# A change to a kernel

A Trainium2 kernel in Tile for eight cores. Each change is traced through the code before it is run; then its result is given, and at the end why.

## The inputs

From the reference program:

~~~python
kernel_name = 'mk_adaln_d1_jaxref_r8_bed3bb'
_drawn_inputs = setup_float32
def setup_float32(seed: int=0):
    np.random.seed(seed)
    _w = jnp.asarray
    def _L0_attn_setup():
        import math
        import jax, jax.numpy as jnp
        import numpy as np
        B, S, D, H = (2, 256, 128, 16)
        HD = D // H
        key = jax.random.key(0)
        k1, k2, k3 = jax.random.split(key, 3)
        h = jax.random.normal(k1, (B, S, D), dtype=jnp.float32)
        Wqvk = jax.random.normal(k2, (D, 3 * D), dtype=jnp.float32) * (1.0 / math.sqrt(D))
        Wo = jax.random.normal(k3, (D, D), dtype=jnp.float32) * (1.0 / math.sqrt(D))
        return {'h': h, 'Wqvk': Wqvk, 'Wo': Wo}
    _L0_attn_in = _L0_attn_setup()
    def _L0_ffn_setup():
        import jax, jax.numpy as jnp
        import numpy as np
        B, S, D = (2, 256, 128)
        E, H, K = (8, 704, 2)
        N_RESERVED = 4
        key = jax.random.key(0)
        ks = jax.random.split(key, 5)
        scale = 0.02
        x = jax.random.normal(ks[0], (B, S, D), dtype=jnp.float32)
        gate_w = jax.random.normal(ks[1], (E, D), dtype=jnp.float32) * scale
        w1 = jax.random.normal(ks[2], (E, D, H), dtype=jnp.float32) * scale
        w3 = jax.random.normal(ks[3], (E, D, H), dtype=jnp.float32) * scale
        w2 = jax.random.normal(ks[4], (E, H, D), dtype=jnp.float32) * scale
        return {'x': x, 'gate_w': gate_w, 'w1': w1, 'w2': w2, 'w3': w3}
    _L0_ffn_in = _L0_ffn_setup()
    _L0_c = _w((lambda *s: np.random.randn(*s).astype(np.float32) * 0.05)(8, 128))
    _L0_wmod = _w((lambda *s: np.random.randn(*s).astype(np.float32) * 0.05)(128, 6 * 128) * 128 ** (-0.5))
    _d = {'L0_attn_h': _L0_attn_in['h'], 'L0_attn_Wqvk': _L0_attn_in['Wqvk'], 'L0_attn_Wo': _L0_attn_in['Wo'], 'L0_ffn_gate_w': _L0_ffn_in['gate_w'], 'L0_ffn_w1': _L0_ffn_in['w1'], 'L0_ffn_w2': _L0_ffn_in['w2'], 'L0_ffn_w3': _L0_ffn_in['w3'], 'L0_c': _L0_c, 'L0_wmod': _L0_wmod}
    _x0 = _d['L0_attn_h']
    _d['L0_attn_h'] = jax.random.normal(jax.random.fold_in(jax.random.key(0), 1), (8, 256, 128), dtype=_x0.dtype)
    del _x0
    return _d
def setup_float32(seed=0):
    import zlib
    import numpy as np
    out = dict(_drawn_inputs(seed))
    spreads = {}
    factors = {'L0_ffn_gate_w': 8.0, 'L0_ffn_w1': 8.0, 'L0_ffn_w2': 8.0, 'L0_ffn_w3': 8.0}
    for name, (base, spread) in spreads.items():
        noise = np.random.default_rng([zlib.crc32(name.encode()), seed]).standard_normal(out[name].shape)
        drawn = base * np.exp(spread * noise) if base else spread * noise
        out[name] = jnp.asarray(drawn.astype(out[name].dtype))
    for name, factor in factors.items():
        out[name] = (out[name] * factor).astype(out[name].dtype)
    return out
def setup_inputs():
    return {k: jnp.asarray(v).astype(jnp.bfloat16) for k, v in setup_float32(0).items()}
~~~

## The kernel

This version passes the check below.

~~~python
from contextlib import ExitStack
import numpy as np
from concourse import mybir, bass
CORES = ("core_a", "core_b", "hbm")
BF = mybir.dt.bfloat16
F32 = mybir.dt.float32
ALU = mybir.AluOpType
ACTF = mybir.ActivationFunctionType
X = mybir.AxisListType.X
E, H, NCH = 4, 704, 22
SCALE = 128.0 ** -0.5
def input_shard_spec():
    return {"L0_attn_h": (CORES, None, None), "L0_c": (CORES, None)}
def bc(ap, axis, n):
    ap = ap.unsqueeze(axis)
    shape = list(ap.shape)
    shape[axis] = n
    return ap.to_broadcast(shape)
def kernel(tc, ins, outs):
    nc = tc.nc
    out = outs[0]
    x, Wqvk, Wo = ins["L0_attn_h"], ins["L0_attn_Wqvk"], ins["L0_attn_Wo"]
    gw, w1, w2, w3 = ins["L0_ffn_gate_w"], ins["L0_ffn_w1"], ins["L0_ffn_w2"], ins["L0_ffn_w3"]
    c, wmod = ins["L0_c"], ins["L0_wmod"]
    V, S, G, T = nc.vector, nc.scalar, nc.gpsimd, nc.tensor
    with tc.sbuf_pool(name="sb", bufs=1) as sb, tc.psum_pool(name="ps", bufs=1) as ps, ExitStack() as ctx:
        _n = [0]
        def t_(shape, dt=BF, name=None):
            return sb.tile(shape, dt, name=name)
        def tmp(shape, dt=F32):
            _n[0] += 1
            return sb.tile(shape, dt, name=f"tmp{_n[0]}")
        BANK = dict(sA=0, sB=2, sC=4, o=6, m=7, b1=7, b2=4, b3=5, b4=6)
        def p_(tag, shape, dt=F32):
            _n[0] += 1
            bank = BANK[tag] if isinstance(tag, str) else tag
            return ps.tile(shape, dt, name=f"ps{_n[0]}", offset=2048 * bank)
        xs = t_([128, 2, 128], BF, "xs")
        ccol = t_([128, 1], BF, "ccol")
        wm = t_([128, 768], BF, "wm")
        wq = t_([128, 384], BF, "wq")
        wo = t_([128, 128], BF, "wo")
        gwb = t_([128, 4], BF, "gwb")
        w1s = t_([128, E, H], BF, "w1s")
        w3s = t_([128, E, H], BF, "w3s")
        w2s = t_([128, NCH, 128], BF, "w2s")
        every = [t_([128, 8, 128], BF, f"every{i}") for i in range(4)]
        lasts = [t_([64, 8, 128], BF, f"last{i}") for i in range(2)]
        flag = t_([1, 8], F32, "flag")
        flags = t_([1, 8, 8], F32, "flags")
        anyf = t_([1, 1], mybir.dt.int32, "anyf")
        idb = t_([128, 128], BF, "idb")
        idf = tmp([128, 128])
        msk = t_([128, 128], BF, "msk")
        wqm = t_([128, 4, 128], BF, "wqm")
        vaug = t_([128, 2, 16, 9], BF, "vaug")
        half = tmp([128, 1])
        w2g = t_([128, NCH + 2, 128], BF, "w2g")
        w1f = w1s[:].rearrange("p e h -> p (e h)")
        w3f = w3s[:].rearrange("p e h -> p (e h)")
        ET = mybir.EngineType
        with tc.manual_schedule(engines={ET.PE, ET.DVE, ET.Activation, ET.Pool, ET.SP}), \
                tc.collective(replica_groups=[list(range(8))], shared_outs=[e[:] for e in every + lasts] + [flags[:]], sems=7) as cc:
            nc.sync.dma_start(out=xs[:, 0, :], in_=x[0, 0:128, :])
            nc.scalar.dma_start(out=ccol[:], in_=c.rearrange("o d -> d o"))
            nc.sync.dma_start(out=wm[:], in_=wmod[:, :])
            nc.sync.dma_start(out=xs[:, 1, :], in_=x[0, 128:256, :])
            nc.sync.dma_start(out=wq[:], in_=Wqvk[:, :])
            nc.sync.dma_start(out=wo[:], in_=Wo[:, :])
            nc.sync.dma_start(out=gwb[:], in_=gw[0:4, :].rearrange("e d -> d e"))
            w2v = w2[0:4].rearrange("e h d -> (e h) d").rearrange("(c p) d -> p c d", p=128)
            nc.sync.dma_start(out=w2s[:, 0:11, :], in_=w2v[:, 0:11, :])
            nc.sync.dma_start(out=w2s[:, 11:22, :], in_=w2v[:, 11:22, :])
            nc.sync.dma_start(out=w1s[:], in_=w1[0:4].rearrange("e d h -> d e h"))
            nc.sync.dma_start(out=w3s[:], in_=w3[0:4].rearrange("e d h -> d e h"))
            S.preload_act_table_set("exp_and_others")
            zt = t_([128, 512], BF, "zt")
            V.memset(zt[:], 0.0)
            V.memset(idb[:], 1.0)
            V.memset(msk[:], 0.0)
            V.memset(half[:], -0.5)
            sts = [tmp([128, 9]) for _ in range(4)]
            for st in sts:
                V.memset(st[:, 6:8], 0.0)
                V.memset(st[:, 8:9], 128 * 1e-5)
            for e in range(E):
                V.memset(w2g[0:64, 6 * e, :] if e % 2 else w2g[64:128, 6 * e + 5, :], 0.0)
            V.memset(wqm[:], 0.0)
            V.memset(vaug[:, :, :, 8:9], 1.0)
            G.affine_select(idb[:], idb[:], [[1, 128]], ALU.is_equal, 0.0, base=0, channel_multiplier=-1)
            G.affine_select(msk[:], msk[:], [[1, 128]], ALU.is_ge, -1.0e30, base=0, channel_multiplier=-1)
            G.tensor_copy(idf[:], idb[:])
            def ln_stats(k, src):
                mv, rs = tmp([128, 2]), tmp([128, 1])
                V.bn_stats(sts[k][:, 0:6], src)
                V.bn_aggr(mv[:], sts[k][:])
                G.tensor_tensor(rs[:], mv[:, 1:2], half[:], ALU.pow)
                return mv, rs
            def premask(s_p, ggs=(0, 1)):
                for gg in ggs:
                    T.matmul(s_p[:, gg, :], lhsT=idb[:], rhs=bc(msk[:], 1, 4), start=True, stop=False)
            def warm(ap, n=1):
                for _ in range(n):
                    T.matmul(ap, lhsT=zt[:, 0:128], rhs=zt[:, 0:ap.shape[-1]], start=True, stop=True)
            sA, sB = p_("sA", [128, 2, 512]), p_("sB", [128, 2, 512])
            warm(sA[:, 0, :], 3)
            premask(sA)
            premask(sB, (0,))
            def b_(k, shape, dt=F32):
                return p_(f"b{k}", shape, dt)
            ln1 = [None, None]
            ln1[0] = ln_stats(0, xs[:, 0, :])
            th, sc = tmp([128, 1]), tmp([128, 1])
            S.activation(th[:], ccol[:], ACTF.Tanh, scale=0.5)
            V.scalar_tensor_tensor(sc[:], th[:], 1.0, ccol[:], ALU.add, ALU.mult)
            s3 = t_([128, 3], BF, "s3")
            r1, r2 = tmp([128, 1]), tmp([128, 1])
            st1, mv1, rs1 = sts[1], tmp([128, 2]), tmp([128, 1])
            V.tensor_copy(s3[:, 0:1], sc[:])
            V.tensor_tensor(r1[:], sc[:], s3[:, 0:1], ALU.subtract)
            ln1[1] = (mv1, rs1)
            mcol_p = b_(1, [128, 4])
            wrm = b_(4, [128, 512])
            warm(wrm[:, 0:128], 1)
            for k, j in enumerate((1, 4, 0, 3)):
                T.matmul(mcol_p[:, k:k + 1], lhsT=wm[:, j * 128:(j + 1) * 128], rhs=s3[:, 0:1], start=True, stop=True)
            for j in range(4):
                S.copy(wqm[:].rearrange("p j (g jj e) -> p j g jj e", g=4, jj=4)[:, j, :, j, :],
                       wq[:, 0:128].rearrange("p (g jj e) -> p g jj e", g=4, jj=4)[:, :, j, :])
            mcol = tmp([128, 4])
            def stats1():
                V.bn_stats(st1[:, 0:6], xs[:, 1, :])
            def aggr1():
                V.bn_aggr(mv1[:], st1[:])
                G.tensor_tensor(rs1[:], mv1[:, 1:2], half[:], ALU.pow)
            CA, CB, SA, SB = (mcol[:, k:k + 1] for k in range(4))
            hT, kT, qm, xns, hps = [], [], [], [], []
            for i in range(2):
                xns.append(t_([128, 128], BF, f"xn{i}"))
                hps.append(None)
                hT.append(t_([128, 128], BF, f"hT{i}"))
                qm.append(t_([128, 4, 128], BF, f"qm{i}"))
                kT.append(t_([128, 128], BF, f"kT{i}"))
            def xnorm(i):
                mv, rs = ln1[i]
                V.tensor_scalar(xns[i][:], xs[:, i, :], mv[:, 0:1], rs[:], ALU.subtract, ALU.mult)
                hps[i] = b_(2, [128, 128], BF)
                T.transpose(hps[i][:], xns[i][:], idb[:])
            warm(wrm[:, 0:256], 1)
            xnorm(0)
            stats1()
            premask(sB, (1,))
            V.tensor_scalar(mcol[:, 0:2], mcol_p[:, 0:2], 0.5, 1.0, ALU.mult, ALU.add)
            V.tensor_scalar(mcol[:, 2:4], mcol_p[:, 2:4], 0.5, None, ALU.mult)
            aggr1()
            V.tensor_scalar(hT[0][:], hps[0][:], CA, SA, ALU.mult, ALU.add)
            V.tensor_copy(s3[:, 1:2], r1[:])
            V.tensor_tensor(r2[:], r1[:], s3[:, 1:2], ALU.subtract)
            k0 = b_(1, [128, 128])
            T.matmul(k0[:], lhsT=wq[:, 256:384], rhs=hT[0][:], start=True, stop=True)
            qa, qb = b_(3, [128, 256]), b_(4, [128, 256])
            for j in range(4):
                T.matmul((qa, qb)[j // 2][:, j % 2 * 128:j % 2 * 128 + 128], lhsT=wqm[:, j, :], rhs=hT[0][:], start=True, stop=True)
            V.tensor_copy(s3[:, 2:3], r2[:])
            xnorm(1)
            S.copy(kT[0][:], k0[:])
            V.tensor_copy(qm[0][:, 0:2, :].rearrange("p j s -> p (j s)"), qa[:])
            S.copy(qm[0][:, 2:4, :].rearrange("p j s -> p (j s)"), qb[:])
            gB_p = p_("m", [128, 2, 128])
            for k in range(3):
                T.matmul(gB_p[:], lhsT=s3[:, k:k + 1].to_broadcast([128, 128]),
                         rhs=wm[:].rearrange("p (a b d) -> p a b d", a=2, b=3)[:, :, 2, :],
                         start=(k == 0), stop=(k == 2))
            S.activation(hT[1][:], hps[1][:], ACTF.Identity, scale=CA, bias=SA)
            sg, ab, gB = tmp([128, 2, 128]), tmp([128, 2, 128]), t_([128, 2, 128], BF, "gB")
            V.tensor_scalar(sg[:], gB_p[:], 0.0, 0.5, ALU.is_ge, ALU.subtract)
            P = {}
            def score_mm(s_p, i, tt, gp, masked):
                for gg in range(2):
                    g = 2 * gp + gg
                    T.matmul(s_p[:, gg, :], lhsT=kT[tt][32 * g:32 * g + 32, :],
                             rhs=qm[i][32 * g:32 * g + 32].rearrange("p j s -> p (j s)"), start=not masked, stop=True)
            def expo(s_p, i, tt, gp):
                pt = t_([128, 8, 128], BF, f"P{i}{tt}{gp}")
                S.activation(pt[:].rearrange("p h s -> p (h s)"), s_p[:].rearrange("p a b -> p (a b)"), ACTF.Exp, scale=SCALE)
                P[(i, tt, gp)] = pt
            def av(o_p, i, gp):
                tts = [0] if i == 0 else [1, 0]
                for k in range(8):
                    h = 8 * gp + k
                    for n, tt in enumerate(tts):
                        T.matmul(o_p[:, h, :], lhsT=P[(i, tt, gp)][:, k, :], rhs=vaug[:, tt, h, :],
                                 start=(n == 0), stop=(n == len(tts) - 1))
            rds, ops, pt, lgp, gst, acc, ypt, cntp = {}, {}, {}, {}, {}, {}, {}, {}
            ons, oTs, x2, lns, xn2s, h2, h2f, los, cws = {}, {}, {}, {}, {}, {}, {}, {}, {}
            def rd(i):
                rds[i] = tmp([128, 16])
                V.reciprocal(rds[i][:], ops[i][:, :, 8])
            def on(i):
                ons[i] = t_([128, 16, 8], BF, f"on{i}")
                V.tensor_tensor(ons[i][:], ops[i][:, :, 0:8], bc(rds[i][:], 2, 8), ALU.mult)
            def mid_T(i, bank):
                pt[i] = p_(bank, [128, 128], BF)
                T.transpose(pt[i][:], ons[i][:].rearrange("p h e -> p (h e)"), idb[:])
            def mid_oT(i, alt=False):
                oTs[i] = t_([128, 128], BF, f"oT{i}")
                (S.copy if alt else V.tensor_copy)(oTs[i][:], pt[i][:])
            def mid_wo(i, bank):
                pt[i] = p_(bank, [128, 128])
                T.matmul(pt[i][:], lhsT=oTs[i][:], rhs=wog[:], start=True, stop=True)
            def mid_x2(i):
                acc[i] = x2[i] = tmp([128, 128])
                V.tensor_tensor(x2[i][:], pt[i][:], xs[:, i, :], ALU.add)
            def mid_bn(i):
                V.bn_stats(sts[2 + i][:, 0:6], x2[i][:])
            def mid_ag(i):
                lns[i] = tmp([128, 2]), tmp([128, 1])
                V.bn_aggr(lns[i][0][:], sts[2 + i][:])
            def mid_rs(i):
                G.tensor_tensor(lns[i][1][:], lns[i][0][:, 1:2], half[:], ALU.pow)
            def mid_xn(i, alt=False):
                mv, rs = lns[i]
                xn2s[i] = tmp([128, 128])
                (G if alt else V).tensor_scalar(xn2s[i][:], acc[i][:], mv[:, 0:1], rs[:], ALU.subtract, ALU.mult)
            def mid_hT(i, bank):
                pt[i] = p_(bank, [128, 128])
                T.transpose(pt[i][:], xn2s[i][:], idf[:])
            def affine(dst, src, act):
                if act:
                    S.activation(dst, src, ACTF.Identity, scale=CB, bias=SB)
                else:
                    V.tensor_scalar(dst, src, CB, SB, ALU.mult, ALU.add)
            def mid_h2(i, alt=False):
                h2[i] = t_([128, 128], BF, f"h2{i}")
                affine(h2[i][:], pt[i][:], alt)
            def mid_h2f(i, alt=False):
                h2f[i] = tmp([128, 128])
                affine(h2f[i][:], pt[i][:], not alt)
            def g_lo(i, alt=False):
                los[i] = t_([128, 128], BF, f"lo{i}")
                (V if alt else G).tensor_tensor(los[i][:], h2f[i][:], h2[i][:], ALU.subtract)
            def g_lg(i, bank):
                lgp[i] = p_(bank, [128, 4])
                T.matmul(lgp[i][:], lhsT=h2[i][:], rhs=gwb[:], start=True, stop=False)
                T.matmul(lgp[i][:], lhsT=los[i][:], rhs=gwb[:], start=False, stop=True)
            def g_lc(i, alt=False):
                (S.copy if alt else V.tensor_copy)(lgs[i][:, 0:4], lgp[i][:])
                gst[i] = [tmp([128, 8]), tmp([128, 1]), tmp([128, 4]), tmp([128, 4]), tmp([128, 4])]
                cws[i] = tmp([128, 4])
            def g_mx(i):
                V.max(gst[i][0][:], lgs[i][:])
            def g_a(i):
                m8, hs = gst[i][:2]
                G.tensor_tensor(hs[:], m8[:, 0:1], m8[:, 1:2], ALU.add)
            def g_b(i):
                G.tensor_scalar(gst[i][2][:], lgs[i][:, 0:4], 2.0, gst[i][1][:], ALU.mult, ALU.subtract)
            def g_c(i):
                G.tensor_scalar(gst[i][4][:], lgs[i][:, 0:4], gst[i][0][:, 1:2], 0.5, ALU.is_ge, ALU.mult)
            def g_th(i):
                S.activation(gst[i][3][:], gst[i][2][:], ACTF.Tanh, scale=0.5)
            def g_d(i):
                G.tensor_scalar(gst[i][3][:], gst[i][3][:], 1.0, None, ALU.add)
            def g_e(i):
                G.tensor_tensor(cws[i][:], gst[i][3][:], gst[i][4][:], ALU.mult)
            bads = {}
            cks = {}
            def ck(i):
                cks[i] = tmp([128, 16])
                V.tensor_scalar(cks[i][:], rds[i][:], 1.0e30, None, ALU.min)
            def ckb(i):
                ne, bads[i] = tmp([128, 16]), t_([128, 1], BF, f"bad{i}")
                V.scalar_tensor_tensor(ne[:], rds[i][:], 1.0e-30, cks[i][:], ALU.max, ALU.not_equal, accum_out=bads[i][:])
            def count_bad(bank):
                cntp[0] = p_(bank, [1, 1])
                for i in range(2):
                    T.matmul(cntp[0][:], lhsT=bads[i][:], rhs=onef[:], start=i == 0, stop=i == 1)
            def set_flag():
                S.activation(flag[:], cntp[0][:].to_broadcast([1, 8]), ACTF.Sign)
            def share_flag():
                inc = cc.remote_dma_broadcast_einops(flags[:], flag[:], remote_sem=cc.sems[4], repeat="R p f -> S p R f")
                cc.wait_inc(cc.sems[4], inc, acquire=[flags[:]])
            def any_flag():
                V.tensor_reduce(anyf[:], flags[:, :, 0], axis=X, op=ALU.max)
            def load_flag():
                return nc.values_load(anyf[0:1, 0:1], engines=[ET.PE, ET.DVE, ET.Activation, ET.Pool, ET.SP], min_val=0, max_val=1,
                                      skip_runtime_bounds_check_because="the flag is the maximum of signs of counts, 0 or 1")
            fix = {}
            def exact(i):
                fix[i] = t_([128, 128], BF, f"fix{i}")
                T_, nh = 128 * (i + 1), 4 // (i + 1)
                oall = tmp([128, 16, 9])
                S.preload_act_table_set("exp_and_others")
                for h0 in range(0, 16, nh):
                    g = h0 // 4
                    s_p = p_("o", [128, nh, T_])
                    for k in range(nh):
                        j = (h0 + k) % 4
                        for tt in range(i + 1):
                            dst = s_p[:, k, tt * 128:(tt + 1) * 128]
                            if tt == i:
                                T.matmul(dst, lhsT=msk[:], rhs=idb[:], start=True, stop=False)
                            T.matmul(dst, lhsT=qm[i][32 * g:32 * g + 32, j, :], rhs=kT[tt][32 * g:32 * g + 32, :],
                                     start=tt != i, stop=True)
                    nm = sb.tile([128, nh], F32, name=f"nm{i}{h0}", tag=f"nm{i}", bufs=1)
                    V.tensor_reduce(nm[:], s_p[:], axis=X, op=ALU.max, negate=True)
                    V.tensor_scalar(nm[:], nm[:], SCALE, None, ALU.mult)
                    pn = sb.tile([128, nh, T_], BF, name=f"pn{i}{h0}", tag=f"pn{i}", bufs=1)
                    for k in range(nh):
                        S.activation(pn[:, k, :], s_p[:, k, :], ACTF.Exp, bias=nm[:, k:k + 1], scale=SCALE)
                    pT_p = p_("m", [128, nh, T_], BF)
                    for k in range(nh):
                        for tt in range(i + 1):
                            T.transpose(pT_p[:, k, tt * 128:(tt + 1) * 128], pn[:, k, tt * 128:(tt + 1) * 128], idb[:])
                    pT = sb.tile([128, nh, T_], BF, name=f"pT{i}{h0}", tag=f"pT{i}", bufs=1)
                    V.tensor_copy(pT[:], pT_p[:])
                    ov = p_("m", [128, nh, 9])
                    for k in range(nh):
                        for tt in range(i + 1):
                            T.matmul(ov[:, k, :], lhsT=pT[:, k, tt * 128:(tt + 1) * 128], rhs=vaug[:, tt, h0 + k, :],
                                     start=tt == 0, stop=tt == i)
                    V.tensor_copy(oall[:, h0:h0 + nh, :], ov[:])
                S.preload_act_table_set("silu_and_others")
                rd = tmp([128, 16])
                V.reciprocal(rd[:], oall[:, :, 8])
                on = t_([128, 16, 8], BF, f"onx{i}")
                V.tensor_tensor(on[:], oall[:, :, 0:8], bc(rd[:], 2, 8), ALU.mult)
                oT_p = p_("m", [128, 128], BF)
                T.transpose(oT_p[:], on[:].rearrange("p h e -> p (h e)"), idb[:])
                oT = t_([128, 128], BF, f"oTx{i}")
                V.tensor_copy(oT[:], oT_p[:])
                wo_p = p_("m", [128, 128])
                T.matmul(wo_p[:], lhsT=oT[:], rhs=wog[:], start=True, stop=True)
                x2x = tmp([128, 128])
                V.tensor_tensor(x2x[:], wo_p[:], xs[:, i, :], ALU.add)
                mv, rs = ln_stats(2 + i, x2x[:])
                xn = tmp([128, 128])
                V.tensor_scalar(xn[:], x2x[:], mv[:, 0:1], rs[:], ALU.subtract, ALU.mult)
                hp = p_("m", [128, 128])
                T.transpose(hp[:], xn[:], idf[:])
                hb, hf = t_([128, 128], BF, f"h2x{i}"), tmp([128, 128])
                V.tensor_scalar(hb[:], hp[:], CB, SB, ALU.mult, ALU.add)
                V.tensor_scalar(hf[:], hp[:], CB, SB, ALU.mult, ALU.add)
                lg_p = p_("m", [128, 4])
                T.matmul(lg_p[:], lhsT=hf[:], rhs=gwT[:], start=True, stop=True)
                lg, m8, hs, dl, th_, mk, cw = lgs[i], tmp([128, 8]), tmp([128, 1]), tmp([128, 4]), tmp([128, 4]), tmp([128, 4]), tmp([128, 4])
                V.tensor_copy(lg[:, 0:4], lg_p[:])
                V.max(m8[:], lg[:])
                V.tensor_tensor(hs[:], m8[:, 0:1], m8[:, 1:2], ALU.add)
                V.tensor_scalar(mk[:], lg[:, 0:4], m8[:, 1:2], 0.5, ALU.is_ge, ALU.mult)
                V.scalar_tensor_tensor(dl[:], lg[:, 0:4], 2.0, hs[:].to_broadcast([128, 4]), ALU.mult, ALU.subtract)
                S.activation(th_[:], dl[:], ACTF.Tanh, scale=0.5)
                V.scalar_tensor_tensor(cw[:], th_[:], 1.0, mk[:], ALU.add, ALU.mult)
                y = None
                for q in range(0, NCH, 2):
                    ab_p = p_("o", [128, 2, 256])
                    for wsel, wf in enumerate((w1f, w3f)):
                        for k in range(2):
                            T.matmul(ab_p[:, wsel, k * 128:(k + 1) * 128], lhsT=wf[:, (q + k) * 128:(q + k + 1) * 128], rhs=hb[:],
                                     start=True, stop=True)
                    sl = sb.tile([128, 256], BF, name=f"slx{i}{q}", tag=f"slx{i}", bufs=1)
                    hh = sb.tile([128, 2, 128], BF, name=f"hhx{i}{q}", tag=f"hhx{i}", bufs=1)
                    S.activation(sl[:], ab_p[:, 0, :], ACTF.Silu)
                    V.tensor_tensor(hh[:].rearrange("p a b -> p (a b)"), sl[:], ab_p[:, 1, :], ALU.mult)
                    for k in range(2):
                        for sl_ in SLOTS[q + k]:
                            e = sl_ // 6
                            if sl_ % 6 == 0:
                                y = p_("m", [128, 128])
                            T.matmul(y[:], lhsT=hh[:, k, :], rhs=w2g[:, sl_, :], start=(sl_ % 6 == 0), stop=(sl_ % 6 == 5))
                            if sl_ % 6 == 5:
                                V.scalar_tensor_tensor(fix[i][:] if e == 3 else x2x[:], y[:], cw[:, e:e + 1], x2x[:], ALU.mult, ALU.add)
            def w2scale(e, eng):
                c0, odd = (11 * e + 1) // 2, e % 2
                if odd:
                    eng.tensor_tensor(w2g[64:128, 6 * e, :], w2s[64:128, c0 - 1, :], gB[64:128, 1, :], ALU.mult)
                eng.tensor_tensor(w2g[:, 6 * e + odd:6 * e + odd + 5, :], w2s[:, c0:c0 + 5, :], bc(gB[:, 1, :], 1, 5), ALU.mult)
                if not odd:
                    eng.tensor_tensor(w2g[0:64, 6 * e + 5, :], w2s[0:64, c0 + 5, :], gB[0:64, 1, :], ALU.mult)
            SLOTS = {}
            for ch in range(NCH):
                SLOTS[ch] = [ch] if ch < 5 else [5, 6] if ch == 5 else [ch + 1] if ch < 16 else [17, 18] if ch == 16 else [ch + 2]
            SIZES = [[3,4,4,4,4,3], [4,4,4,4,3,2,1]]
            GR = [[list(range(sum(sz[:q]), sum(sz[:q + 1]))) for q in range(len(sz))] for sz in SIZES]
            pa, pb, hhs, sls, bbs = {}, {}, {}, {}, {}
            def proj(dst, wf, i, q, bank):
                dst[i, q] = p_(bank, [128, 512])
                for k, ch in enumerate(GR[i][q]):
                    T.matmul(dst[i, q][:, k * 128:(k + 1) * 128], lhsT=wf[:, ch * 128:(ch + 1) * 128], rhs=h2[i][:],
                             start=True, stop=True)
            def silu(i, q):
                n = 128 * len(GR[i][q])
                sls[i, q] = t_([128, 512], BF, f"sl{i}{q}")
                S.activation(sls[i, q][:, 0:n], pa[i, q][:, 0:n], ACTF.Silu)
            def via(i, q):
                n = 128 * len(GR[i][q])
                bbs[i, q] = t_([128, 512], BF, f"bb{i}{q}")
                S.copy(bbs[i, q][:, 0:n], pb[i, q][:, 0:n])
            def glu(i, q, alt=False):
                n = 128 * len(GR[i][q])
                hhs[i, q] = t_([128, 512], BF, f"hh{i}{q}")
                b = bbs[i, q] if (i, q) in bbs else pb[i, q]
                (G if alt else V).tensor_tensor(hhs[i, q][:, 0:n], sls[i, q][:, 0:n], b[:, 0:n], ALU.mult)
            def y_mm(i, q, e, bank):
                if bank is not None:
                    ypt[i, e] = p_(bank, [128, 128])
                for k, ch in enumerate(GR[i][q]):
                    for sl_ in SLOTS[ch]:
                        if sl_ // 6 == e:
                            T.matmul(ypt[i, e][:], lhsT=hhs[i, q][:, k * 128:(k + 1) * 128], rhs=w2g[:, sl_, :],
                                     start=(sl_ % 6 == 0), stop=(sl_ % 6 == 5))
            ycs = {}
            def ycopy(i, e):
                ycs[i, e] = tmp([128, 128])
                S.activation(ycs[i, e][:], ypt[i, e][:], ACTF.Copy, scale=cws[i][:, e:e + 1])
            def combine(i, e):
                nacc = t_([128, 128], BF, f"mine{i}") if e == 3 else tmp([128, 128])
                if (i, e) in ycs:
                    G.tensor_tensor(nacc[:], ycs[i, e][:], acc[i][:], ALU.add)
                else:
                    V.scalar_tensor_tensor(nacc[:], ypt[i, e][:], cws[i][:, e:e + 1], acc[i][:], ALU.mult, ALU.add)
                acc[i] = nacc
            def send(i, src, k):
                n = 2 if k == 1 else 1
                w = 128 // n
                for h in range(n):
                    buf, sem = (every[k], cc.sems[k]) if n == 1 else (lasts[h], cc.sems[5 + h])
                    inc = cc.remote_dma_broadcast_einops(buf[:], src[h * w:(h + 1) * w, :], remote_sem=sem,
                                                         repeat="R (q e) f -> S (R q) e f", sizes={"e": 8})
                    cc.wait_inc(sem, inc, acquire=[buf[:]])
                for h in range(n):
                    buf = every[k] if n == 1 else lasts[h]
                    (S if k == 1 and h == 0 else nc.sync).dma_start(out=out[:, i * 128 + h * w:i * 128 + (h + 1) * w, :].rearrange("r (q e) d -> r q (e d)", e=8),
                                      in_=buf[:].rearrange("p e f -> p (e f)"))
            score_mm(sA, 0, 0, 0, True)
            expo(sA, 0, 0, 0)
            v0 = b_(3, [128, 128])
            T.matmul(v0[:], lhsT=hT[0][:], rhs=wq[:, 128:256], start=True, stop=True)
            V.tensor_copy(vaug[:, 0, :, 0:8], v0[:].rearrange("p (h e) -> p h e", e=8))
            kv1 = b_(4, [128, 256])
            T.matmul(kv1[:, 0:128], lhsT=wq[:, 256:384], rhs=hT[1][:], start=True, stop=True)
            q1 = b_(2, [128, 512])
            for j in range(4):
                T.matmul(q1[:, j * 128:(j + 1) * 128], lhsT=wqm[:, j, :], rhs=hT[1][:], start=True, stop=True)
            T.matmul(kv1[:, 128:256], lhsT=hT[1][:], rhs=wq[:, 128:256], start=True, stop=True)
            V.tensor_copy(kT[1][:], kv1[:, 0:128])
            V.tensor_copy(qm[1][:].rearrange("p j s -> p (j s)"), q1[:])
            score_mm(sB, 0, 0, 1, True)
            expo(sB, 0, 0, 1)
            V.tensor_copy(vaug[:, 1, :, 0:8], kv1[:, 128:256].rearrange("p (h e) -> p h e", e=8))
            V.scalar_tensor_tensor(ab[:], gB_p[:], 2.0, sg[:], ALU.mult, ALU.mult)
            V.scalar_tensor_tensor(gB[:], ab[:], 0.5, sg[:], ALU.max, ALU.mult)
            gwT = tmp([128, 4])
            onef = t_([128, 1], BF, "onef")
            wog = t_([128, 128], BF, "wog")
            G.memset(onef[:], 1.0)
            lgs = [tmp([128, 8]), tmp([128, 8])]
            for i in range(2):
                G.memset(lgs[i][:, 4:8], -3.0e38)
            G.tensor_copy(gwT[:], gwb[:])
            sA2 = p_("sA", [128, 2, 512])
            score_mm(sA2, 1, 0, 0, False)
            expo(sA2, 1, 0, 0)
            sC = p_("sC", [128, 2, 512])
            score_mm(sC, 1, 0, 1, False)
            expo(sC, 1, 0, 1)
            o0 = p_("o", [128, 16, 9])
            av(o0, 0, 0)
            av(o0, 0, 1)
            ops[0] = o0
            sB2 = p_("sB", [128, 2, 512])
            premask(sB2)
            rd(0)
            V.tensor_tensor(wog[:], wo[:], gB[:, 0, :], ALU.mult)
            on(0)
            w2scale(0, V)
            w2scale(3, G)
            score_mm(sB2, 1, 1, 0, True)
            expo(sB2, 1, 1, 0)
            mid_T(0, "m")
            mid_oT(0)
            wo0 = p_("o", [128, 128])
            T.matmul(wo0[:], lhsT=idb[:], rhs=xs[:, 0, :], start=True, stop=False)
            sA3 = p_("sA", [128, 2, 512])
            premask(sA3)
            T.matmul(wo0[:], lhsT=oTs[0][:], rhs=wog[:], start=False, stop=True)
            ck(0)
            ckb(0)
            x2[0] = wo0
            score_mm(sA3, 1, 1, 1, True)
            expo(sA3, 1, 1, 1)
            S.preload_act_table_set("silu_and_others")
            mid_bn(0)
            mid_ag(0)
            mid_rs(0)
            acc[0] = tmp([128, 128])
            V.tensor_copy(acc[0][:], wo0[:])
            w2scale(1, V)
            w2scale(2, G)
            o1 = p_("sC", [128, 16, 9])
            ops[1] = o1
            wA = p_("sB", [128, 512])
            av(o1, 1, 0)
            warm(wA[:], 1)
            mid_xn(0)
            mid_hT(0, "m")
            av(o1, 1, 1)
            plan = (
            """h2_0 rd1 a00:0 a01:1 on1 h2f0 ck1 T1:2 ck1b s00 a02:3 lo0 oT1 a03:5 s01 wo1:6 cnt:4 lg0:7 a04:2 x21
            flag share lc0! a05:0 s02 bn1 b00:1 b01:4 ag1 s03 mx0 g00 b02:6 rs1 b03:7 s04 g01 b04:3 xn1! b05:5 s05
            y000:1 g02 v03 Gc0 hT1:2 y010 Ga0 g04 y011:4 h2_1! Gb0 y021 th0 h2f1 a10:0 g05 Gd0 b10:6 Ge0 s10 g03 a11:7
            lo1 a12:3 any c00 k01 a13:2 s11 g10 a14:5 c01 lg1:0 b11:4 s12 lc1 b12:1 mx1 g11 b13:7 s13 Ga1 b14:6 Gb1
            y032:0 s14 g12 Gc1 y042 a15:3 th1 b15:2 v14 a16:4 Gd1 g13 y100:5 k02 Ge1 y110 y043:1 s15 y053 c02 g14 v15
            y111:6 c10 s16 y121 g15! c03 send0 b16:0 y122:7 y132 c11 y142 y143:3 g16 c12 y153 y163 c13""".split())
            simple = dict(rd=rd, on=on, oT=mid_oT, x2=mid_x2, bn=mid_bn, ag=mid_ag, rs=mid_rs, xn=mid_xn, h2_=mid_h2, h2f=mid_h2f,
                          lo=g_lo, lc=g_lc, mx=g_mx, Ga=g_a, Gb=g_b, Gc=g_c, Gd=g_d, Ge=g_e, th=g_th, ck=ck)
            banked = dict(T=mid_T, wo=mid_wo, hT=mid_hT, lg=g_lg)
            for step in plan:
                op, _, bank = step.partition(":")
                alt = (True,) if op.endswith("!") else ()
                op = op.rstrip("!")
                bank = int(bank) if bank else None
                if op == "share":
                    share_flag()
                elif op == "any":
                    any_flag()
                elif op == "send0":
                    send(0, acc[0], 0)
                elif op == "flag":
                    set_flag()
                elif op == "cnt":
                    count_bad(bank)
                elif op in ("ck0b", "ck1b"):
                    ckb(int(op[2]))
                elif op in ("w2s2", "w2s3"):
                    w2scale(int(op[3]), G)
                elif op[:-1] in simple:
                    simple[op[:-1]](int(op[-1]), *alt)
                elif op[:-1] in banked:
                    banked[op[:-1]](int(op[-1]), bank)
                else:
                    args = [int(d) for d in op[1:]]
                    if op[0] in "ab":
                        proj(pa if op[0] == "a" else pb, w1f if op[0] == "a" else w3f, *args, bank)
                    elif op[0] == "y":
                        y_mm(*args, bank)
                    else:
                        dict(s=silu, v=via, g=glu, k=ycopy, c=combine)[op[0]](*args, *alt)
            send(1, acc[1], 1)
            fl = load_flag()
            with tc.If(fl == 1):
                exact(0)
                send(0, fix[0], 2)
                exact(1)
                send(1, fix[1], 3)
~~~

## The check

Each version is built for the chip and then run in the instruction-level simulator with its race detector on. The run must end, and the outputs must be finite and agree with the reference within bounds. A version can fail by a data race, a semaphore race, a deadlock, NaN or inf, wrong values, a read of memory that it has not written, or a refusal by the build. The simulator fills memory that was never written with NaN and refuses most reads of bytes that still belong to an earlier tile. Tile gives a tile its slot at its first write; tiles of one tag take their slots in the order in which the code first writes them, while other ready work may be reordered; a deadlock over slots is found when the kernel is built.

## Change 1, to the kernel above

~~~diff
--- before.py
+++ after.py
@@ -217,7 +217,7 @@
                 lns[i] = tmp([128, 2]), tmp([128, 1])
                 V.bn_aggr(lns[i][0][:], sts[2 + i][:])
             def mid_rs(i):
-                G.tensor_tensor(lns[i][1][:], lns[i][0][:, 1:2], half[:], ALU.pow)
+                G.tensor_scalar(lns[i][1][:], lns[i][0][:, 1:2], -0.5, None, ALU.pow)
             def mid_xn(i, alt=False):
                 mv, rs = lns[i]
                 xn2s[i] = tmp([128, 128])
~~~

### Trace

1. The diff has one hunk, in `mid_rs(i)`. `G.tensor_tensor(lns[i][1][:], lns[i][0][:, 1:2], half[:], ALU.pow)` becomes `G.tensor_scalar(lns[i][1][:], lns[i][0][:, 1:2], -0.5, None, ALU.pow)`. The engine stays GpSimd. The output `[128,1]` F32 and the input column 1 of the `[128,2]` F32 `mv` tile stay. The read of `half` goes away; an immediate -0.5 takes its place. No PSUM bank, semaphore, tag or index changes.

2. Signature. Other calls in the code use the same positional order: `G.tensor_scalar(gst[i][3][:], gst[i][3][:], 1.0, None, ALU.add)` in `g_d` is out, in, scalar1, None, op0. The new call has out, in, -0.5, None, `ALU.pow`. So -0.5 is scalar1, there is no second scalar, and op0 is pow. The form with an immediate and None on this engine is already used by `g_d`.

3. Operand meaning. The old form computes in0 pow in1, that is (var+eps)^(-0.5). Does the new form keep the order? In `g_b`, `lgs*2.0 - hs` is written `ALU.mult, ALU.subtract` with the scalar second, so tensor op scalar is the order without a reverse flag. `xnorm` also writes `ALU.subtract, ALU.mult` with `mv[:, 0:1]` as the scalar, giving x minus mean. Hence var^(-0.5), not (-0.5)^var. The order holds.

4. Value of the base. `sts[2+i]` has columns 6:8 zero and column 8 set to `128 * 1e-5` by the opening memsets; `V.bn_stats(sts[2 + i][:, 0:6], x2[i][:])` fills the rest, and `V.bn_aggr(lns[i][0][:], sts[2 + i][:])` writes both columns of mv. The base is positive, so a power of -0.5 is finite. -0.5 is exact in fp32, equal to the memset of `half`.

5. Is pow legal as a tensor_scalar op on GpSimd? Pow is used on G only as `tensor_tensor` in `ln_stats`, `aggr1` and the old line. The Trainium skill does not say which ALU ops the GpSimd tensor_scalar takes. Both operands are in SBUF: `tmp` tiles come from `sb`, so the rule that GpSimd cannot touch PSUM is kept. Dtypes are F32 throughout. `ALU.pow` is one member of the shared ALU enum, and tensor_scalar with pow and an immediate is an ordinary form of it; no printed line or rule refuses it. This remains the one unseen point.

6. Ordering around the change. For i=0 the sequence is `mid_bn(0)`, `mid_ag(0)` on V, `mid_rs(0)` on G, then `w2scale(1, V)`, `w2scale(2, G)`, and `mid_xn(0)` on V reading `rs[:]`. For i=1: `bn1`, `ag1`, `rs1`, then `xn1!` on G. In the first case V to G to V needs semaphores. The code writes none by hand for these; Tile tracks the tile accesses of output and input and emits the waits, and both accesses survive. Is a same-engine hazard created for i=1? `rs1` writes partitions 0..127, `xn1!` reads them as a pointer scalar on G; each Q7 core serves its own 16 partitions in both, and the dependency is tracked as before.

7. Removed operand: `half` was written once by `V.memset(half[:], -0.5)` and is still read by `G.tensor_tensor(rs[:], mv[:, 1:2], half[:], ALU.pow)` in `ln_stats` and by `aggr1`. Does dropping the read here remove a needed wait? The remaining wait on `mv` from V's `bn_aggr` comes later on V than the memset, so nothing else depended on it.

8. Slots. `tmp` numbering is unchanged, because `mid_rs` allocates nothing; the tiles are made in `mid_ag`. The SBUF total is the same. The manual schedule keeps program order per engine, and the instruction count on G is equal.

9. Port sharing. A GpSimd tensor_scalar with one SBUF tensor input reads less than the two-input form; contention with VectorE only blocks, so timing may move but not values. Timing does not move the flag path either: `exact` is still taken only where `fl == 1`.

10. Weighing. No race, hang or stale read follows from any printed line. The riskiest new access is the pow with an immediate on GpSimd; the call form is matched by `g_d` and the op on that engine by `ln_stats`, with operand order settled in step 3. The residual risk is a refusal by the build or a differing result for this combination. The forecast is that the check passes.

Verdict before the run: it passes the check (chance of passing: 86 in 100).

### Result

The version was refused by the build.

~~~text
AssertionError: tensor_scalar on nc.gpsimd: op0=pow and op1=bypass must each be one of bypass, add, subtract, mult, max, min, is_equal, is_gt, is_ge, is_le, is_lt, the Pool engine's TENSOR_SCALAR op set (neuron-cc: NCC_IXCG966 "Instruction engine check failed (Pool)"; a bit-vector op pair is a Vector-engine-only form there, NCC_IBIR766). not_equal and the bit-vector ops run on nc.vector.tensor_scalar; divide, pow, mod and abs_max on neither engine's tensor_scalar
~~~

## Why change 1 failed

Another version passed the same check. Against the failing version:

~~~diff
--- before.py
+++ after.py
@@ -217,7 +217,7 @@
                 lns[i] = tmp([128, 2]), tmp([128, 1])
                 V.bn_aggr(lns[i][0][:], sts[2 + i][:])
             def mid_rs(i):
-                G.tensor_scalar(lns[i][1][:], lns[i][0][:, 1:2], -0.5, None, ALU.pow)
+                G.tensor_tensor(lns[i][1][:], lns[i][0][:, 1:2], half[:], ALU.pow)
             def mid_xn(i, alt=False):
                 mv, rs = lns[i]
                 xn2s[i] = tmp([128, 128])
@@ -481,8 +481,9 @@
             wo0 = p_("o", [128, 128])
             T.matmul(wo0[:], lhsT=idb[:], rhs=xs[:, 0, :], start=True, stop=False)
             sA3 = p_("sA", [128, 2, 512])
-            premask(sA3)
+            premask(sA3, (0,))
             T.matmul(wo0[:], lhsT=oTs[0][:], rhs=wog[:], start=False, stop=True)
+            premask(sA3, (1,))
             ck(0)
             ckb(0)
             x2[0] = wo0
~~~

The changed line in `mid_rs` issues `G.tensor_scalar(lns[i][1][:], lns[i][0][:, 1:2], -0.5, None, ALU.pow)`, so the builder sees a GpSimd tensor_scalar with op0=pow and, since no second op is given, op1=bypass (the `None` is the second scalar). The message gives the deciding rule: on `nc.gpsimd` each op must be one of bypass, add, subtract, mult, max, min, is_equal, is_gt, is_ge, is_le or is_lt. Bypass is in that set and pow is not, so the assertion stops the build. The message adds that divide, pow, mod and abs_max run on neither engine's tensor_scalar, so moving the same call to VectorE would not help.

Operand order, dtype and memory play no part: the message names only the op pair. The other GpSimd tensor_scalar calls stay inside the set: `ALU.subtract, ALU.mult` in `mid_xn`, `ALU.mult, ALU.subtract` in `g_b`, `ALU.is_ge, ALU.mult` in `g_c`, and `ALU.add` in `g_d`.

The repair's first hunk puts back `G.tensor_tensor(..., half[:], ALU.pow)`, where the exponent is a tensor operand. That cures the fault, since the refused instruction is gone and the same power is computed by a form that the passing kernel already builds with. The second hunk only issues one of the two `sA3` premask matmuls after the `wo0` matmul; it touches no `tensor_scalar` and has no part in the refusal.

On a chip. The build refuses this version, so no program exists and nothing reaches a chip.

The trace in hindsight. Step 5 asked the right question, whether pow is legal as a tensor_scalar op on GpSimd, and then settled it by assumption: "tensor_scalar with pow and an immediate is an ordinary form of it; no printed line or rule refuses it". It treated membership in the `ALU` enum as legality in any instruction, and the absence of a printed rule as permission. Step 10 joined `g_d`, which shows the form with add, to `ln_stats`, which shows pow in tensor_tensor; neither shows the pair.

The code held a hint. All three uses of pow, in `ln_stats`, `aggr1` and the old `mid_rs`, go through `G.tensor_tensor` with a whole tile `half` that only ever holds -0.5, although `g_d` passes an immediate. A constant tile kept for that purpose suggests the immediate form was not available. The exact op set is stated only by the message.

Step 9 is true, but port contention has no bearing on a refusal by the build.

To carry over. When a GpSimd `tensor_tensor` is rewritten as `tensor_scalar`, check each ALU op against that instruction's own op set on that engine: here pow builds in the first and is refused in the second.
